# Gated cross-attention and FFN block in raw Bass: merged constant loads, a shorter start with TensorE warm-up, and the FFN tail moved one step later in the pipeline

A Trainium2 kernel in raw Bass, reviewed for correctness before it was run.

## The reference

~~~python
import numpy as np
import jax
import jax.numpy as jnp
def _softmax(x, axis=-1):
    return jax.nn.softmax(x, axis=axis)
def _gelu(x):
    return jax.nn.gelu(x, approximate=True)
def _silu(x):
    return jax.nn.silu(x)
def _sigmoid(x):
    return jax.nn.sigmoid(x)
def _layernorm(x, axis=-1, eps=1e-05):
    m = jnp.mean(x, axis=axis, keepdims=True)
    v = jnp.var(x, axis=axis, keepdims=True)
    return (x - m) / jnp.sqrt(v + eps)
def _scatter_add(tgt, idx, src, axis=0):
    return tgt.at[idx].add(src)
def _segment_sum(src, seg, n):
    return jax.ops.segment_sum(src, seg, n)
kernel_name = 'mk_flamingo_gated_d1_seqx_r4_bf30a1'
def setup_inputs(seed: int=0):
    np.random.seed(seed)
    _w = jnp.asarray
    def _rec_inputs():
        import jax
        import jax.numpy as jnp
        _rk = jax.random.key(seed)
        x = -0.0003929 + 0.9999 * jax.random.normal(jax.random.fold_in(_rk, 1), (16, 128, 256), jnp.float32)
        _lenS = 128 - jax.random.randint(jax.random.fold_in(_rk, 7), (16,), 0, max(1, 128 // 4) + 1, jnp.int32)
        _lenS2 = 128 - jax.random.randint(jax.random.fold_in(_rk, 8), (16,), 0, max(1, 128 // 4) + 1, jnp.int32)
        _ctx_1024P = jax.random.normal(jax.random.fold_in(_rk, 11), (16, 16, 256), jnp.float32)
        _ctx_1024c = jax.random.dirichlet(jax.random.fold_in(_rk, 511), 0.3 * jnp.ones((16,), jnp.float32), (16, 128))
        _ctx_1024t = jnp.einsum('bsk,bkd->bsd', _ctx_1024c, _ctx_1024P)
        _ctx_1024t = _ctx_1024t * jax.lax.rsqrt(jnp.mean(jnp.square(_ctx_1024t)) + 1e-12) * 0.953939
        ctx_1024 = 2.81802e-05 + 1.00001 * (_ctx_1024t + 0.3 * jax.random.normal(jax.random.fold_in(_rk, 611), (16, 128, 256), jnp.float32))
        _g = jax.random.normal(jax.random.fold_in(_rk, 9001), (2, 1), jnp.float32)
        _g = jnp.sign(_g) * jnp.maximum(jnp.abs(_g), 1.0) + (_g == 0) * 1.0
        g_xattn = _g[0]
        g_ffn = _g[1]
        return (x, ctx_1024, g_xattn, g_ffn)
    x, ctx_1024, g_xattn, g_ffn = _rec_inputs()
    def _L0_xattn_setup():
        import jax, jax.numpy as jnp
        import numpy as np
        WINDOW_SIZE = 20
        NEG_BIG = -100000000.0
        def band_mask(S):
            idx = jnp.arange(S)
            return jnp.where(jnp.abs(idx[:, None] - idx[None, :]) <= WINDOW_SIZE, 0.0, NEG_BIG).astype(jnp.float32)
        key = jax.random.key(seed)
        k1, k2, k3, k4 = jax.random.split(key, 4)
        B, S, Dq, Dk = (8, 512, 256, 256)
        queries = jax.random.normal(k1, (B, S, Dq), dtype=jnp.float32)
        keys = jax.random.normal(k2, (B, S, Dk), dtype=jnp.float32)
        lim = 1.0 / np.sqrt(Dk)
        W_reduce = jax.random.uniform(k3, (Dq, Dk), jnp.float32, -lim, lim)
        b_reduce = jax.random.uniform(k4, (Dq,), jnp.float32, -lim, lim)
        return {'queries': queries, 'keys': keys, 'W_reduce': W_reduce, 'b_reduce': b_reduce}
    _L0_xattn_all = _L0_xattn_setup()
    _L0_xattn_in = {k: v for k, v in _L0_xattn_all.items() if k in ('W_reduce', 'b_reduce')}
    del _L0_xattn_all
    def _L0_ffn_setup():
        import jax, jax.numpy as jnp
        import numpy as np
        FEATURES = 256
        D_IN = 256
        def fp8_gemm_optimized(x, input_scale, kernel, kernel_scale):
            s_in = input_scale[0]
            s_k = kernel_scale[0]
            x_q = (x.astype(jnp.float32) / s_in).astype(jnp.float8_e4m3fn)
            k_q = (kernel.astype(jnp.float32) / s_k).astype(jnp.float8_e4m3fn)
            y = jnp.dot(x_q.astype(jnp.float32), k_q.astype(jnp.float32), preferred_element_type=jnp.float32)
            return y * (s_in * s_k)
        key = jax.random.key(seed)
        kx, kk, kb = jax.random.split(key, 3)
        x = jax.random.normal(kx, (4, 2048, D_IN), dtype=jnp.float32)
        limit = np.sqrt(6.0 / (D_IN + FEATURES)).astype(np.float32)
        kernel = jax.random.uniform(kk, (D_IN, FEATURES), dtype=jnp.float32, minval=-limit, maxval=limit).astype(jnp.bfloat16)
        input_scale = jnp.ones((1,), dtype=jnp.float32)
        kernel_scale = jnp.ones((1,), dtype=jnp.float32)
        bias = jnp.zeros((FEATURES,), dtype=jnp.bfloat16)
        return {'x': x, 'kernel': kernel, 'input_scale': input_scale, 'kernel_scale': kernel_scale, 'bias': bias}
    _L0_ffn_all = _L0_ffn_setup()
    _L0_ffn_in = {k: v for k, v in _L0_ffn_all.items() if k in ('kernel', 'input_scale', 'kernel_scale', 'bias')}
    del _L0_ffn_all
    return {'x': x, 'ctx_1024': ctx_1024, 'g_xattn': g_xattn, 'g_ffn': g_ffn, 'L0_xattn_W_reduce': _L0_xattn_in['W_reduce'], 'L0_xattn_b_reduce': _L0_xattn_in['b_reduce'], 'L0_ffn_kernel': _L0_ffn_in['kernel'], 'L0_ffn_input_scale': _L0_ffn_in['input_scale'], 'L0_ffn_kernel_scale': _L0_ffn_in['kernel_scale'], 'L0_ffn_bias': _L0_ffn_in['bias']}
def reference(x, ctx_1024, g_xattn, g_ffn, L0_xattn_W_reduce, L0_xattn_b_reduce, L0_ffn_kernel, L0_ffn_input_scale, L0_ffn_kernel_scale, L0_ffn_bias):
    import jax
    import jax.numpy as jnp
    def _L0_xattn_ref(queries, keys, W_reduce, b_reduce):
        import jax, jax.numpy as jnp
        import numpy as np
        WINDOW_SIZE = 20
        NEG_BIG = -100000000.0
        def band_mask(S):
            idx = jnp.arange(S)
            return jnp.where(jnp.abs(idx[:, None] - idx[None, :]) <= WINDOW_SIZE, 0.0, NEG_BIG).astype(jnp.float32)
        values = keys
        keys_r = jnp.einsum('bkd,qd->bkq', keys, W_reduce) + b_reduce
        sims = jnp.einsum('bqd,bkd->bqk', queries, keys_r)
        sims = sims + band_mask(queries.shape[1])
        weights = jax.nn.softmax(sims, axis=-1)
        return jnp.einsum('bqk,bkd->bqd', weights, values)
    def _L0_ffn_ref(x, kernel, input_scale, kernel_scale, bias):
        import jax, jax.numpy as jnp
        import numpy as np
        FEATURES = 256
        D_IN = 256
        def fp8_gemm_optimized(x, input_scale, kernel, kernel_scale):
            s_in = input_scale[0]
            s_k = kernel_scale[0]
            x_q = (x.astype(jnp.float32) / s_in).astype(jnp.float8_e4m3fn)
            k_q = (kernel.astype(jnp.float32) / s_k).astype(jnp.float8_e4m3fn)
            y = jnp.dot(x_q.astype(jnp.float32), k_q.astype(jnp.float32), preferred_element_type=jnp.float32)
            return y * (s_in * s_k)
        dtype = jnp.bfloat16
        x = x.astype(dtype)
        orig_shape = x.shape
        x2 = x.reshape(-1, x.shape[-1])
        y = fp8_gemm_optimized(x2, input_scale, kernel, kernel_scale)
        y = y.astype(dtype) + bias
        return y.reshape(orig_shape[:-1] + (FEATURES,))
    x = x + jnp.tanh(g_xattn[0]) * _L0_xattn_ref(_layernorm(x, axis=-1), ctx_1024, L0_xattn_W_reduce, L0_xattn_b_reduce)
    x = x + jnp.tanh(g_ffn[0]) * _L0_ffn_ref(_layernorm(x, axis=-1), L0_ffn_kernel, L0_ffn_input_scale, L0_ffn_kernel_scale, L0_ffn_bias)
    return x
_drawn_inputs = setup_inputs
def setup_inputs(seed=0):
    import zlib
    import numpy as np
    out = dict(_drawn_inputs(seed))
    spreads = {'L0_ffn_bias': (0.0, 0.1)}
    factors = {}
    for name, (base, spread) in spreads.items():
        noise = np.random.default_rng([zlib.crc32(name.encode()), seed]).standard_normal(out[name].shape)
        drawn = base * np.exp(spread * noise) if base else spread * noise
        out[name] = jnp.asarray(drawn.astype(out[name].dtype))
    for name, factor in factors.items():
        out[name] = (out[name] * factor).astype(out[name].dtype)
    return out
~~~

## The kernel before

This version passed the check below.

~~~python
from contextlib import ExitStack
import concourse.bass as bass
from concourse import mybir
F32 = mybir.dt.float32
BF16 = mybir.dt.bfloat16
FP8 = mybir.dt.float8e4
I32 = mybir.dt.int32
ALU = mybir.AluOpType
ACT = mybir.ActivationFunctionType
P = 128
WINDOW = 20
EPS = 1e-5
OUTSIDE = 1e30
ROUND_4_BITS = 1.5 * 2.0 ** 20
E4M3_LEAST_NORMAL = 2.0 ** -6
E4M3_LARGEST = 448.0
def flamingo_block(nc, x, x_t, ctx, ctx_t, w_t, b_col, b_row, w_ffn, bias_ffn, scalars, out):
    D = 256
    DC = D // P
    PAIR = 2 * D
    PAIRS = x.shape[1] // PAIR
    NB = 2
    assert x.shape[0] == P and PAIRS >= 8 and PAIRS % 2 == 0
    with ExitStack() as stack:
        def sb(name, shape, dt=F32):
            return stack.enter_context(nc.sbuf_tensor(name, shape, dt))
        def bank(name, shape, dt=F32):
            return stack.enter_context(nc.psum_tensor(name, shape, dt))
        def sem(name):
            return stack.enter_context(nc.semaphore(name))
        x_sb = sb("x_sb", [P, PAIRS * PAIR])
        ctx_sb = sb("ctx_sb", [P, PAIRS * PAIR])
        ctxt_sb = sb("ctxt_sb", [P, PAIRS * PAIR])
        xt_sb = sb("xt_sb", [P, 2, DC, NB, P])
        keys_sb = sb("keys_sb", [P, 2, DC, NB, P])
        neg_sb = sb("neg_sb", [P, 2, NB, P])
        probs_sb = sb("probs_sb", [P, 2, NB, P])
        probst_sb = sb("probst_sb", [P, 2, NB, P])
        normed_sb = sb("normed_sb", [P, 2, NB, DC, P], BF16)
        quant_sb = sb("quant_sb", [P, 2, NB, DC, P], FP8)
        wide_sb = sb("wide_sb", [P, 2, NB, DC, P], BF16)
        y_sb = sb("y_sb", [P, 2, NB, D], BF16)
        negmin_sb = sb("negmin_sb", [P, 2, NB])
        rowsum_sb = sb("rowsum_sb", [P, 2, NB])
        recip_sb = sb("recip_sb", [P, 2, NB])
        gate_sb = sb("gate_sb", [P, 2, NB])
        bn1_sb = sb("bn1_sb", [P, 2, NB, 6])
        mv1_sb = sb("mv1_sb", [P, 2, NB, 2])
        var1_sb = sb("var1_sb", [P, 2, NB])
        rstd1_sb = sb("rstd1_sb", [P, 2, NB])
        bn2_sb = sb("bn2_sb", [P, 2, NB, 6])
        mv2_sb = sb("mv2_sb", [P, 2, NB, 2])
        var2_sb = sb("var2_sb", [P, 2, NB])
        negmean2_sb = sb("negmean2_sb", [P, 2, NB])
        rstd2_sb = sb("rstd2_sb", [P, 2, NB])
        w_sb = sb("w_sb", [P, DC, D])
        wc_sb = sb("wc_sb", [P, DC, D])
        wstat_sb = sb("wstat_sb", [P, DC + 1, 6])
        wmean_sb = sb("wmean_sb", [P, DC + 1, 2])
        bcol_sb = sb("bcol_sb", [P, DC])
        brow_sb = sb("brow_sb", [P, D])
        bc_sb = sb("bc_sb", [P, DC])
        wf_sb = sb("wf_sb", [P, DC * D], BF16)
        wq_sb = sb("wq_sb", [P, DC, D], BF16)
        bias_sb = sb("bias_sb", [P, NB, D], BF16)
        scal_sb = sb("scal_sb", [P, 4])
        tanh_sb = sb("tanh_sb", [P, 2])
        inv_sb = sb("inv_sb", [P, 2])
        prod_sb = sb("prod_sb", [P, 1])
        half_sb = sb("half_sb", [P, NB])
        band_sb = sb("band_sb", [P, P])
        ident_sb = sb("ident_sb", [P, P])
        identb_sb = sb("identb_sb", [P, P], BF16)
        r_u = sb("r_u", [P, PAIR])
        r_m = sb("r_m", [P, PAIR])
        r_q = sb("r_q", [P, PAIR])
        keys_ps = bank("keys_ps", [P, DC, NB * P])
        scores_ps = [bank(f"scores_ps{h}", [P, 512]) for h in range(NB)]
        probst_ps = bank("probst_ps", [P, 4, P])
        attn_ps = [bank(f"attn_ps{h}", [P, 512]) for h in range(NB)]
        normedt_ps = bank("normedt_ps", [P, 2 * NB, DC, P], BF16)
        ffn_ps = bank("ffn_ps", [P, NB, D])
        x_landed = [sem("x_landed0"), sem("x_landed1")]
        xt_landed = [sem("xt_landed0"), sem("xt_landed1")]
        ctx_landed = [sem("ctx_landed0"), sem("ctx_landed1")]
        ctxt_landed = [sem("ctxt_landed0"), sem("ctxt_landed1")]
        w_landed = sem("w_landed")
        b_landed = sem("b_landed")
        scalars_landed = sem("scalars_landed")
        ffn_landed = sem("ffn_landed")
        stored = sem("stored")
        pool_step = sem("pool_step")
        consts_made = sem("consts_made")
        tanh_made = sem("tanh_made")
        inv_made = sem("inv_made")
        w_centred = sem("w_centred")
        dve_step = sem("dve_step")
        wq_made = sem("wq_made")
        keys_done = sem("keys_done")
        keys_copied = sem("keys_copied")
        scores_done = sem("scores_done")
        masked = sem("masked")
        probs_done = sem("probs_done")
        probst_done = sem("probst_done")
        probst_copied = sem("probst_copied")
        attn_done = sem("attn_done")
        recip_done = sem("recip_done")
        gate_done = sem("gate_done")
        resid_done = sem("resid_done")
        bn1_done = sem("bn1_done")
        stats1_done = sem("stats1_done")
        var1_done = sem("var1_done")
        rstd1_done = sem("rstd1_done")
        bn2_done = sem("bn2_done")
        stats2_done = sem("stats2_done")
        var2_done = sem("var2_done")
        rstd2_done = sem("rstd2_done")
        normed = sem("normed")
        normedt_done = sem("normedt_done")
        quantized = sem("quantized")
        ffn_done = sem("ffn_done")
        y_copied = sem("y_copied")
        y_biased = sem("y_biased")
        result_done = sem("result_done")
        block = stack.enter_context(nc.Block())
        def landed_count(p, parity):
            return (p - parity) * 8 + 16
        def run(engine, step, first, last, lo, hi):
            for i in range(first, lo):
                step(i, i % 2)
            for i in range(lo, hi, 2):
                step(i, lo % 2, full=True)
                step(i + 1, (lo + 1) % 2, full=True)
            for i in range(hi, last + 1):
                step(i, i % 2)
        def cols(p, start, size):
            return bass.ds(p * PAIR + start, size)
        @block.sync
        def _(sp):
            def load(p, parity, first=False):
                for dst, src, landed in ((ctxt_sb, ctx_t, ctxt_landed), (x_sb, x, x_landed), (ctx_sb, ctx, ctx_landed)):
                    if not first:
                        sp.wait_ge(landed[parity], landed_count(p - 2, parity))
                    sp.dma_start(dst[:, cols(p, 0, PAIR)], src[:, cols(p, 0, PAIR)]).then_inc(landed[parity], 16)
                    if dst is ctxt_sb:
                        if not first:
                            sp.wait_ge(scores_done, (p - 2) * NB + NB)
                        sp.dma_start(xt_sb[:, parity].rearrange("p c b r -> p (c b r)"),
                                     x_t[:, cols(p, 0, PAIR)]).then_inc(xt_landed[parity], 16)
            def store(p):
                sp.wait_ge(result_done, p * NB + NB)
                sp.dma_start(out[:, cols(p, 0, PAIR)], x_sb[:, cols(p, 0, PAIR)]).then_inc(stored, 16)
            def step(i, parity, full=False):
                if full or i + 2 < PAIRS:
                    load(i + 2, parity)
                if full or i >= 2:
                    store(i - 2)
            sp.dma_start(w_sb[:, :, :].rearrange("p c o -> p (c o)"), w_t).then_inc(w_landed, 16)
            load(0, 0, first=True)
            load(1, 1, first=True)
            run(sp, step, 0, PAIRS + 1, 2, 6)
            sp.wait_ge(stored, 16 * PAIRS)
        @block.gpsimd
        def _(pool):
            made = [0]
            def link(ins):
                made[0] += 1
                ins.then_inc(pool_step, 1)
                pool.wait_ge(pool_step, made[0])
            link(nc.gpsimd.memset(ident_sb[:, :], 0.0))
            link(nc.gpsimd.affine_select(out=ident_sb[:, :], in_=ident_sb[:, :], compare_op=ALU.not_equal, fill=1.0,
                                         base=0, pattern=[[-1, P]], channel_multiplier=1))
            link(nc.gpsimd.memset(half_sb[:, :], -0.5))
            link(nc.gpsimd.memset(band_sb[:, :], 0.0))
            link(nc.gpsimd.affine_select(out=band_sb[:, :], in_=band_sb[:, :], compare_op=ALU.is_ge, fill=OUTSIDE,
                                         base=WINDOW, pattern=[[-1, P]], channel_multiplier=1))
            link(nc.gpsimd.affine_select(out=band_sb[:, :], in_=band_sb[:, :], compare_op=ALU.is_ge, fill=OUTSIDE,
                                         base=WINDOW, pattern=[[1, P]], channel_multiplier=-1))
            nc.gpsimd.tensor_copy(identb_sb[:, :], ident_sb[:, :]).then_inc(consts_made, 1)
            def rstd1(p, s):
                pool.wait_ge(stats1_done, p * NB + NB)
                nc.gpsimd.tensor_scalar(var1_sb[:, s, :], mv1_sb[:, s, :, 1], 1.0, EPS,
                                        ALU.mult, ALU.add).then_inc(var1_done, 1)
                pool.wait_ge(var1_done, p + 1)
                nc.gpsimd.tensor_tensor(rstd1_sb[:, s, :], var1_sb[:, s, :], half_sb[:, :],
                                        ALU.pow).then_inc(rstd1_done, 1)
            def norm2(p, s):
                pool.wait_ge(stats2_done, p * NB + NB)
                nc.gpsimd.tensor_scalar(var2_sb[:, s, :], mv2_sb[:, s, :, 1], 1.0, EPS,
                                        ALU.mult, ALU.add).then_inc(var2_done, 1)
                nc.gpsimd.tensor_scalar(negmean2_sb[:, s, :], mv2_sb[:, s, :, 0], -1.0, 0.0,
                                        ALU.mult, ALU.add).then_inc(var2_done, 1)
                pool.wait_ge(var2_done, p * 2 + 2)
                nc.gpsimd.tensor_tensor(rstd2_sb[:, s, :], var2_sb[:, s, :], half_sb[:, :],
                                        ALU.pow).then_inc(rstd2_done, 1)
                pool.wait_ge(rstd2_done, p + 1)
                for h in range(NB):
                    nc.gpsimd.tensor_scalar(normed_sb[:, s, h].rearrange("p c r -> p (c r)"), x_sb[:, cols(p, h * D, D)],
                                            negmean2_sb[:, s, h:h + 1], rstd2_sb[:, s, h:h + 1],
                                            ALU.add, ALU.mult).then_inc(normed, 1)
            def step(i, parity, full=False):
                if full or 0 <= i - 1 < PAIRS:
                    norm2(i - 1, 1 - parity)
                if full or i + 1 < PAIRS:
                    rstd1(i + 1, 1 - parity)
            rstd1(0, 0)
            run(pool, step, 0, PAIRS, 2, 6)
        @block.scalar
        def _(act):
            act.dma_start(scal_sb[:, :], scalars.partition_broadcast(P)).then_inc(scalars_landed, 16)
            act.dma_start(bcol_sb[:, :], b_col).then_inc(b_landed, 16)
            act.dma_start(brow_sb[:, :], b_row.partition_broadcast(P)).then_inc(b_landed, 16)
            act.dma_start(wf_sb[:, :], w_ffn).then_inc(ffn_landed, 16)
            for h in range(NB):
                act.dma_start(bias_sb[:, h, :], bias_ffn.partition_broadcast(P)).then_inc(ffn_landed, 16)
            act.wait_ge(scalars_landed, 16)
            nc.scalar.activation(tanh_sb[:, :], scal_sb[:, 0:2], ACT.Tanh).then_inc(tanh_made, 1)
            def copy_keys(p, s):
                act.wait_ge(keys_done, p + 1)
                for c in range(DC):
                    ins = nc.scalar.activation(keys_sb[:, s, c].rearrange("p b k -> p (b k)"), keys_ps[:, c, :],
                                               ACT.Identity, bias=bc_sb[:, c:c + 1])
                ins.then_inc(keys_copied, 1)
            def softmax(p, s):
                for h in range(NB):
                    act.wait_ge(masked, p * NB + h + 1)
                    nc.scalar.activation(probs_sb[:, s, h], neg_sb[:, s, h], ACT.Exp, bias=negmin_sb[:, s, h:h + 1],
                                         scale=-1.0, accum_out=rowsum_sb[:, s, h:h + 1]).then_inc(probs_done, 1)
            def copy_probst(p, s):
                act.wait_ge(probst_done, p + 1)
                nc.scalar.copy(probst_sb[:, s], probst_ps[:, 0:NB, :]).then_inc(probst_copied, 1)
            def quantize(p, s):
                act.wait_ge(normedt_done, p + 1)
                if p is 0:
                    act.wait_ge(inv_made, 1)
                nc.scalar.activation(quant_sb[:, s].rearrange("p b c r -> p (b c r)"),
                                     normedt_ps[:, 0:NB].rearrange("p b c r -> p (b c r)"), ACT.Copy,
                                     scale=inv_sb[:, 0:1], saturate=False).then_inc(quantized, 1)
            def copy_y(p, s):
                act.wait_ge(ffn_done, p + 1)
                nc.scalar.activation(y_sb[:, s], ffn_ps[:, :, :], ACT.Copy, scale=prod_sb[:, 0:1]).then_inc(y_copied, 1)
            def step(i, parity, full=False):
                if full or i < PAIRS:
                    softmax(i, parity)
                if full or i >= 2:
                    copy_y(i - 2, parity)
                if full or i < PAIRS:
                    copy_probst(i, parity)
                if full or i + 1 < PAIRS:
                    copy_keys(i + 1, 1 - parity)
                if full or 0 <= i - 1 < PAIRS:
                    quantize(i - 1, 1 - parity)
            act.wait_ge(w_centred, 1)
            copy_keys(0, 0)
            run(act, step, 0, PAIRS + 1, 2, 6)
        @block.vector
        def _(dve):
            made = [0]
            def link(ins):
                made[0] += 1
                ins.then_inc(dve_step, 1)
                dve.wait_ge(dve_step, made[0])
            def centre_weights():
                dve.wait_ge(w_landed, 16)
                for c in range(DC):
                    nc.vector.bn_stats(wstat_sb[:, c, :], w_sb[:, c, :])
                dve.wait_ge(b_landed, 32)
                link(nc.vector.bn_stats(wstat_sb[:, DC, :], brow_sb[:, :]))
                for c in range(DC + 1):
                    ins = nc.vector.bn_aggr(wmean_sb[:, c, :], wstat_sb[:, c, :])
                link(ins)
                for c in range(DC):
                    nc.vector.tensor_scalar(wc_sb[:, c, :], w_sb[:, c, :], wmean_sb[:, c, 0:1], -1.0,
                                            ALU.subtract, ALU.mult)
                nc.vector.tensor_scalar(bc_sb[:, :], bcol_sb[:, :], wmean_sb[:, DC, 0:1], -1.0,
                                        ALU.subtract, ALU.mult).then_inc(w_centred, 1)
            def scales():
                dve.wait_ge(scalars_landed, 16)
                nc.vector.tensor_scalar(prod_sb[:, :], scal_sb[:, 2:3], scal_sb[:, 3:4], None, ALU.mult)
                link(nc.vector.reciprocal(inv_sb[:, :], scal_sb[:, 2:4]))
            def round_e4m3fn(dst, src, scale):
                link(nc.vector.tensor_scalar(r_u[:, :], src, scale, None, ALU.mult))
                link(nc.vector.tensor_scalar(r_m[:, :].bitcast(I32), r_u[:, :].bitcast(I32), 0x7F800000, None,
                                             ALU.bitwise_and))
                link(nc.vector.tensor_scalar(r_m[:, :], r_m[:, :], E4M3_LEAST_NORMAL, ROUND_4_BITS, ALU.max, ALU.mult))
                link(nc.vector.tensor_tensor(r_q[:, :], r_u[:, :], r_m[:, :], ALU.add))
                link(nc.vector.tensor_tensor(r_q[:, :], r_q[:, :], r_m[:, :], ALU.subtract))
                link(nc.vector.tensor_tensor(r_u[:, :], r_q[:, :], r_q[:, :], ALU.mult))
                link(nc.vector.tensor_scalar(r_u[:, :], r_u[:, :], E4M3_LARGEST ** 2, 3e38, ALU.is_gt, ALU.mult))
                link(nc.vector.tensor_tensor(r_u[:, :], r_u[:, :], r_u[:, :], ALU.add))
                link(nc.vector.tensor_tensor(r_u[:, :], r_u[:, :], r_u[:, :], ALU.subtract))
                return nc.vector.tensor_tensor(dst, r_q[:, :], r_u[:, :], ALU.add)
            def bn1(p, s, h):
                if h == 0:
                    dve.wait_ge(x_landed[s], landed_count(p, s))
                nc.vector.bn_stats(bn1_sb[:, s, h, :], x_sb[:, cols(p, h * D, D)]).then_inc(bn1_done, 1)
            def aggr1(p, s):
                dve.wait_ge(bn1_done, p * NB + NB)
                for h in range(NB):
                    nc.vector.bn_aggr(mv1_sb[:, s, h, :], bn1_sb[:, s, h, :]).then_inc(stats1_done, 1)
            def mask(p, s):
                dve.wait_ge(rstd1_done, p + 1)
                for h in range(NB):
                    dve.wait_ge(scores_done, p * NB + h + 1)
                    nc.vector.tensor_tensor_reduce(neg_sb[:, s, h], scores_ps[h][:, 0:P], band_sb[:, :],
                                                   rstd1_sb[:, s, h:h + 1], 3e38, ALU.add, ALU.min,
                                                   negmin_sb[:, s, h:h + 1]).then_inc(masked, 1)
            def residual(p, s):
                dve.wait_ge(gate_done, p + 1)
                for h in range(NB):
                    dve.wait_ge(attn_done, p * NB + h + 1)
                    xs = x_sb[:, cols(p, h * D, D)]
                    nc.vector.scalar_tensor_tensor(out=xs, in0=attn_ps[h][:, 0:D], scalar=gate_sb[:, s, h:h + 1], in1=xs,
                                                   op0=ALU.mult, op1=ALU.add).then_inc(resid_done, 1)
            def bn2(p, s):
                for h in range(NB):
                    dve.wait_ge(resid_done, p * NB + h + 1)
                    nc.vector.bn_stats(bn2_sb[:, s, h, :], x_sb[:, cols(p, h * D, D)]).then_inc(bn2_done, 1)
            def aggr2(p, s):
                dve.wait_ge(bn2_done, p * NB + NB)
                for h in range(NB):
                    nc.vector.bn_aggr(mv2_sb[:, s, h, :], bn2_sb[:, s, h, :]).then_inc(stats2_done, 1)
            def reciprocal(p, s):
                dve.wait_ge(probs_done, p * NB + NB)
                nc.vector.reciprocal(recip_sb[:, s, :], rowsum_sb[:, s, :]).then_inc(recip_done, 1)
            def gate(p, s):
                dve.wait_ge(recip_done, p + 1)
                nc.vector.tensor_scalar(gate_sb[:, s, :], recip_sb[:, s, :], tanh_sb[:, 0:1], None,
                                        ALU.mult).then_inc(gate_done, 1)
            def add_bias(p, s):
                dve.wait_ge(y_copied, p + 1)
                nc.vector.tensor_tensor(y_sb[:, s], y_sb[:, s], bias_sb[:, :, :], ALU.add).then_inc(y_biased, 1)
            def result(p, s):
                dve.wait_ge(y_biased, p + 1)
                for h in range(NB):
                    xs = x_sb[:, cols(p, h * D, D)]
                    nc.vector.scalar_tensor_tensor(out=xs, in0=y_sb[:, s, h], scalar=tanh_sb[:, 1:2], in1=xs,
                                                   op0=ALU.mult, op1=ALU.add).then_inc(result_done, 1)
            def step(i, parity, full=False):
                other = 1 - parity
                if full or 0 <= i - 1 < PAIRS:
                    residual(i - 1, other)
                if full or i < PAIRS:
                    mask(i, parity)
                if full or 0 <= i - 1 < PAIRS:
                    bn2(i - 1, other)
                if full or i + 1 < PAIRS:
                    bn1(i + 1, other, 0)
                if full or 0 <= i - 1 < PAIRS:
                    aggr2(i - 1, other)
                if full or i + 1 < PAIRS:
                    bn1(i + 1, other, 1)
                if full or i < PAIRS:
                    reciprocal(i, parity)
                if full or i + 1 < PAIRS:
                    aggr1(i + 1, other)
                if full or i < PAIRS:
                    gate(i, parity)
                if full or i >= 2:
                    add_bias(i - 2, parity)
                    result(i - 2, parity)
                if i is 0:
                    dve.wait_ge(ffn_landed, 48)
                    round_e4m3fn(wq_sb[:, :, :].rearrange("p c f -> p (c f)"), wf_sb[:, :],
                                 inv_sb[:, 1:2]).then_inc(wq_made, 1)
            centre_weights()
            scales()
            nc.vector.memset(r_u[:, 0:1], 0.0).then_inc(inv_made, 1)
            bn1(0, 0, 0)
            bn1(0, 0, 1)
            aggr1(0, 0)
            dve.wait_ge(tanh_made, 1)
            dve.wait_ge(consts_made, 1)
            run(dve, step, 0, PAIRS + 1, 2, 6)
        @block.tensor
        def _(pe):
            def keys(p, s, o):
                if o == 0:
                    pe.wait_ge(ctxt_landed[s], landed_count(p, s))
                    if p is not 0:
                        pe.wait_ge(keys_copied, p)
                for c in range(DC):
                    ins = nc.tensor.matmul(keys_ps[:, o, :], wc_sb[:, c, o * P:(o + 1) * P],
                                           ctxt_sb[:, cols(p, c * NB * P, NB * P)],
                                           start=(c == 0), stop=(c == DC - 1))
                if o == DC - 1:
                    ins.then_inc(keys_done, 1)
            def scores(p, s):
                pe.wait_ge(xt_landed[s], landed_count(p, s))
                pe.wait_ge(keys_copied, p + 1)
                if p is not 0:
                    pe.wait_ge(masked, p * NB)
                for h in range(NB):
                    for c in range(DC):
                        ins = nc.tensor.matmul(scores_ps[h][:, 0:P], xt_sb[:, s, c, h, :], keys_sb[:, s, c, h, :],
                                               start=(c == 0), stop=(c == DC - 1))
                    ins.then_inc(scores_done, 1)
            def transpose_probs(p, s):
                pe.wait_ge(probs_done, p * NB + NB)
                if p is not 0:
                    pe.wait_ge(probst_copied, p)
                for h in range(NB):
                    ins = nc.tensor.transpose(probst_ps[:, h, :], probs_sb[:, s, h], ident_sb[:, :])
                ins.then_inc(probst_done, 1)
            def attend(p, s):
                pe.wait_ge(ctx_landed[s], landed_count(p, s))
                pe.wait_ge(probst_copied, p + 1)
                if p is not 0:
                    pe.wait_ge(resid_done, p * NB)
                for h in range(NB):
                    nc.tensor.matmul(attn_ps[h][:, 0:D], probst_sb[:, s, h], ctx_sb[:, cols(p, h * D, D)],
                                     start=True, stop=True).then_inc(attn_done, 1)
            def transpose_normed(p, s):
                pe.wait_ge(normed, p * NB + NB)
                if p is not 0:
                    pe.wait_ge(quantized, p)
                for h in range(NB):
                    for c in range(DC):
                        ins = nc.tensor.transpose(normedt_ps[:, h, c, :], normed_sb[:, s, h, c, :], identb_sb[:, :])
                ins.then_inc(normedt_done, 1)
            def ffn(p, s):
                pe.wait_ge(quantized, p + 1)
                if p is 0:
                    pe.wait_ge(wq_made, 1)
                else:
                    pe.wait_ge(y_copied, p)
                for h in range(NB):
                    for c in range(DC):
                        ins = nc.tensor.matmul(ffn_ps[:, h, :], quant_sb[:, s, h, c, :], wq_sb[:, c, :],
                                               start=(c == 0), stop=(c == DC - 1))
                ins.then_inc(ffn_done, 1)
            def step(i, parity, full=False):
                if full or i < PAIRS:
                    scores(i, parity)
                if full or i >= 2:
                    ffn(i - 2, parity)
                if full or i + 1 < PAIRS:
                    keys(i + 1, 1 - parity, 0)
                if full or i < PAIRS:
                    transpose_probs(i, parity)
                if full or i + 1 < PAIRS:
                    keys(i + 1, 1 - parity, 1)
                if full or i < PAIRS:
                    attend(i, parity)
                if full or 0 <= i - 1 < PAIRS:
                    transpose_normed(i - 1, 1 - parity)
            pe.wait_ge(w_centred, 1)
            for o in range(DC):
                keys(0, 0, o)
            pe.wait_ge(consts_made, 1)
            run(pe, step, 0, PAIRS + 1, 2, 6)
def kernel(x, ctx_1024, g_xattn, g_ffn, L0_xattn_W_reduce, L0_xattn_b_reduce, L0_ffn_kernel, L0_ffn_input_scale,
           L0_ffn_kernel_scale, L0_ffn_bias):
    import numpy as np
    import concourse.bacc as bacc
    from concourse.bass_utils import run_bass_kernel_spmd
    x, ctx, w, wf = (np.asarray(a) for a in (x, ctx_1024, L0_xattn_W_reduce, L0_ffn_kernel))
    B, S, D = x.shape
    chunks = D // P
    def rows(a):
        return np.ascontiguousarray(a.transpose(1, 0, 2).reshape(S, B * D))
    def features(a):
        return np.ascontiguousarray(a.reshape(B // 2, 2, S, chunks, P).transpose(4, 0, 3, 1, 2).reshape(P, B * D))
    arrays = {
        "x": rows(x),
        "x_t": features(x),
        "ctx": rows(ctx),
        "ctx_t": features(ctx),
        "w_t": np.ascontiguousarray(w.T.reshape(chunks, P, D).transpose(1, 0, 2).reshape(P, chunks * D)),
        "b_col": np.ascontiguousarray(np.asarray(L0_xattn_b_reduce).reshape(chunks, P).T),
        "b_row": np.asarray(L0_xattn_b_reduce),
        "w_ffn": np.ascontiguousarray(wf.reshape(chunks, P, D).transpose(1, 0, 2).reshape(P, chunks * D)),
        "bias_ffn": np.asarray(L0_ffn_bias),
        "scalars": np.concatenate([np.asarray(a) for a in (g_xattn, g_ffn, L0_ffn_input_scale, L0_ffn_kernel_scale)]),
    }
    nc = bacc.Bacc("TRN2", target_bir_lowering=False, num_devices=1)
    args = [nc.dram_tensor(f"in_{name}", a.shape, mybir.dt.from_np(a.dtype), kind="ExternalInput").ap()
            for name, a in arrays.items()]
    out = nc.dram_tensor("out", (S, B * D), F32, kind="ExternalOutput").ap()
    flamingo_block(nc, *args, out)
    r = run_bass_kernel_spmd(nc, [{f"in_{name}": a for name, a in arrays.items()}], core_ids=[0])
    got = r.results[0]["out"]
    return np.ascontiguousarray(got.reshape(S, B, D).transpose(1, 0, 2))
~~~

## The change

The change shortens the start-up and relaxes the steady-state pipeline. The six small loads on the ScalarE queue become two host-packed arrays, `small` and `ffn_consts`, loaded from the sync queue. The Exp table is preloaded, and TensorE runs zero matmuls while weights arrive. Weight and bias centring signal separately, so the first keys matmul can start after half of the weights. The normalised transpose, quantisation, bias add, residual and store each move later by a step, and the FFN weight rounding is split over two steps with bf16 intermediates.

~~~diff
--- before.py
+++ after.py
@@ -13,9 +13,10 @@
 OUTSIDE = 1e30
 ROUND_4_BITS = 1.5 * 2.0 ** 20
 E4M3_LEAST_NORMAL = 2.0 ** -6
 E4M3_LARGEST = 448.0
-def flamingo_block(nc, x, x_t, ctx, ctx_t, w_t, b_col, b_row, w_ffn, bias_ffn, scalars, out):
+WARM_UP = 8
+def flamingo_block(nc, x, x_t, ctx, ctx_t, w_t, small, ffn_consts, out):
     D = 256
     DC = D // P
     PAIR = 2 * D
     PAIRS = x.shape[1] // PAIR
@@ -56,15 +57,17 @@
         w_sb = sb("w_sb", [P, DC, D])
         wc_sb = sb("wc_sb", [P, DC, D])
         wstat_sb = sb("wstat_sb", [P, DC + 1, 6])
         wmean_sb = sb("wmean_sb", [P, DC + 1, 2])
-        bcol_sb = sb("bcol_sb", [P, DC])
-        brow_sb = sb("brow_sb", [P, D])
+        small_sb = sb("small_sb", [P, 4 + DC + D])
+        scal_sb = small_sb[:, 0:4]
+        bcol_sb = small_sb[:, 4:4 + DC]
+        brow_sb = small_sb[:, 4 + DC:4 + DC + D]
         bc_sb = sb("bc_sb", [P, DC])
-        wf_sb = sb("wf_sb", [P, DC * D], BF16)
+        ffnc_sb = sb("ffnc_sb", [P, (DC + NB) * D], BF16)
+        wf_sb = ffnc_sb[:, 0:DC * D]
+        bias_sb = ffnc_sb[:, DC * D:(DC + NB) * D].rearrange("p (b f) -> p b f", b=NB)
         wq_sb = sb("wq_sb", [P, DC, D], BF16)
-        bias_sb = sb("bias_sb", [P, NB, D], BF16)
-        scal_sb = sb("scal_sb", [P, 4])
         tanh_sb = sb("tanh_sb", [P, 2])
         inv_sb = sb("inv_sb", [P, 2])
         prod_sb = sb("prod_sb", [P, 1])
         half_sb = sb("half_sb", [P, NB])
@@ -72,9 +75,11 @@
         ident_sb = sb("ident_sb", [P, P])
         identb_sb = sb("identb_sb", [P, P], BF16)
         r_u = sb("r_u", [P, PAIR])
         r_m = sb("r_m", [P, PAIR])
-        r_q = sb("r_q", [P, PAIR])
+        r_q = sb("r_q", [P, PAIR], BF16)
+        r_c = sb("r_c", [P, PAIR], BF16)
+        warm_sb = sb("warm_sb", [P, PAIR], BF16)
         keys_ps = bank("keys_ps", [P, DC, NB * P])
         scores_ps = [bank(f"scores_ps{h}", [P, 512]) for h in range(NB)]
         probst_ps = bank("probst_ps", [P, 4, P])
         attn_ps = [bank(f"attn_ps{h}", [P, 512]) for h in range(NB)]
@@ -84,17 +89,18 @@
         xt_landed = [sem("xt_landed0"), sem("xt_landed1")]
         ctx_landed = [sem("ctx_landed0"), sem("ctx_landed1")]
         ctxt_landed = [sem("ctxt_landed0"), sem("ctxt_landed1")]
         w_landed = sem("w_landed")
-        b_landed = sem("b_landed")
-        scalars_landed = sem("scalars_landed")
+        small_landed = sem("small_landed")
         ffn_landed = sem("ffn_landed")
         stored = sem("stored")
         pool_step = sem("pool_step")
         consts_made = sem("consts_made")
         tanh_made = sem("tanh_made")
-        inv_made = sem("inv_made")
+        scales_made = sem("scales_made")
         w_centred = sem("w_centred")
+        b_centred = sem("b_centred")
+        zeros_made = sem("zeros_made")
         dve_step = sem("dve_step")
         wq_made = sem("wq_made")
         keys_done = sem("keys_done")
         keys_copied = sem("keys_copied")
@@ -152,14 +158,16 @@
                 sp.dma_start(out[:, cols(p, 0, PAIR)], x_sb[:, cols(p, 0, PAIR)]).then_inc(stored, 16)
             def step(i, parity, full=False):
                 if full or i + 2 < PAIRS:
                     load(i + 2, parity)
-                if full or i >= 2:
-                    store(i - 2)
+                if full or i >= 3:
+                    store(i - 3)
             sp.dma_start(w_sb[:, :, :].rearrange("p c o -> p (c o)"), w_t).then_inc(w_landed, 16)
+            sp.dma_start(small_sb[:, :], small).then_inc(small_landed, 16)
             load(0, 0, first=True)
+            sp.dma_start(ffnc_sb[:, :], ffn_consts).then_inc(ffn_landed, 16)
             load(1, 1, first=True)
-            run(sp, step, 0, PAIRS + 1, 2, 6)
+            run(sp, step, 0, PAIRS + 2, 3, 5)
             sp.wait_ge(stored, 16 * PAIRS)
         @block.gpsimd
         def _(pool):
             made = [0]
@@ -206,15 +214,10 @@
             rstd1(0, 0)
             run(pool, step, 0, PAIRS, 2, 6)
         @block.scalar
         def _(act):
-            act.dma_start(scal_sb[:, :], scalars.partition_broadcast(P)).then_inc(scalars_landed, 16)
-            act.dma_start(bcol_sb[:, :], b_col).then_inc(b_landed, 16)
-            act.dma_start(brow_sb[:, :], b_row.partition_broadcast(P)).then_inc(b_landed, 16)
-            act.dma_start(wf_sb[:, :], w_ffn).then_inc(ffn_landed, 16)
-            for h in range(NB):
-                act.dma_start(bias_sb[:, h, :], bias_ffn.partition_broadcast(P)).then_inc(ffn_landed, 16)
-            act.wait_ge(scalars_landed, 16)
+            nc.scalar.preload_act_table(ACT.Exp)
+            act.wait_ge(small_landed, 16)
             nc.scalar.activation(tanh_sb[:, :], scal_sb[:, 0:2], ACT.Tanh).then_inc(tanh_made, 1)
             def copy_keys(p, s):
                 act.wait_ge(keys_done, p + 1)
                 for c in range(DC):
@@ -231,27 +234,29 @@
                 nc.scalar.copy(probst_sb[:, s], probst_ps[:, 0:NB, :]).then_inc(probst_copied, 1)
             def quantize(p, s):
                 act.wait_ge(normedt_done, p + 1)
                 if p is 0:
-                    act.wait_ge(inv_made, 1)
+                    act.wait_ge(scales_made, 2)
                 nc.scalar.activation(quant_sb[:, s].rearrange("p b c r -> p (b c r)"),
                                      normedt_ps[:, 0:NB].rearrange("p b c r -> p (b c r)"), ACT.Copy,
                                      scale=inv_sb[:, 0:1], saturate=False).then_inc(quantized, 1)
             def copy_y(p, s):
                 act.wait_ge(ffn_done, p + 1)
+                if p >= 2:
+                    act.wait_ge(result_done, (p - 1) * NB)
                 nc.scalar.activation(y_sb[:, s], ffn_ps[:, :, :], ACT.Copy, scale=prod_sb[:, 0:1]).then_inc(y_copied, 1)
             def step(i, parity, full=False):
                 if full or i < PAIRS:
                     softmax(i, parity)
                 if full or i >= 2:
+                    quantize(i - 2, parity)
+                if full or i < PAIRS:
+                    copy_probst(i, parity)
+                if full or i + 1 < PAIRS:
+                    copy_keys(i + 1, 1 - parity)
+                if full or i >= 2:
                     copy_y(i - 2, parity)
-                if full or i < PAIRS:
-                    copy_probst(i, parity)
-                if full or i + 1 < PAIRS:
-                    copy_keys(i + 1, 1 - parity)
-                if full or 0 <= i - 1 < PAIRS:
-                    quantize(i - 1, 1 - parity)
-            act.wait_ge(w_centred, 1)
+            act.wait_ge(b_centred, 1)
             copy_keys(0, 0)
             run(act, step, 0, PAIRS + 1, 2, 6)
         @block.vector
         def _(dve):
@@ -262,35 +267,41 @@
                 dve.wait_ge(dve_step, made[0])
             def centre_weights():
                 dve.wait_ge(w_landed, 16)
                 for c in range(DC):
-                    nc.vector.bn_stats(wstat_sb[:, c, :], w_sb[:, c, :])
-                dve.wait_ge(b_landed, 32)
-                link(nc.vector.bn_stats(wstat_sb[:, DC, :], brow_sb[:, :]))
-                for c in range(DC + 1):
+                    ins = nc.vector.bn_stats(wstat_sb[:, c, :], w_sb[:, c, :])
+                link(ins)
+                for c in range(DC):
                     ins = nc.vector.bn_aggr(wmean_sb[:, c, :], wstat_sb[:, c, :])
                 link(ins)
                 for c in range(DC):
                     nc.vector.tensor_scalar(wc_sb[:, c, :], w_sb[:, c, :], wmean_sb[:, c, 0:1], -1.0,
-                                            ALU.subtract, ALU.mult)
-                nc.vector.tensor_scalar(bc_sb[:, :], bcol_sb[:, :], wmean_sb[:, DC, 0:1], -1.0,
-                                        ALU.subtract, ALU.mult).then_inc(w_centred, 1)
+                                            ALU.subtract, ALU.mult).then_inc(w_centred, 1)
+            def centre_bias():
+                dve.wait_ge(small_landed, 16)
+                link(nc.vector.bn_stats(wstat_sb[:, DC, :], brow_sb))
+                link(nc.vector.bn_aggr(wmean_sb[:, DC, :], wstat_sb[:, DC, :]))
+                nc.vector.tensor_scalar(bc_sb[:, :], bcol_sb, wmean_sb[:, DC, 0:1], -1.0,
+                                        ALU.subtract, ALU.mult).then_inc(b_centred, 1)
             def scales():
-                dve.wait_ge(scalars_landed, 16)
-                nc.vector.tensor_scalar(prod_sb[:, :], scal_sb[:, 2:3], scal_sb[:, 3:4], None, ALU.mult)
-                link(nc.vector.reciprocal(inv_sb[:, :], scal_sb[:, 2:4]))
-            def round_e4m3fn(dst, src, scale):
-                link(nc.vector.tensor_scalar(r_u[:, :], src, scale, None, ALU.mult))
+                nc.vector.tensor_scalar(prod_sb[:, :], scal_sb[:, 2:3], scal_sb[:, 3:4], None,
+                                        ALU.mult).then_inc(scales_made, 1)
+                nc.vector.reciprocal(inv_sb[:, :], scal_sb[:, 2:4]).then_inc(scales_made, 1)
+            def round_weights():
+                dve.wait_ge(ffn_landed, 16)
+                dve.wait_ge(scales_made, 2)
+                link(nc.vector.tensor_scalar(r_u[:, :], wf_sb, inv_sb[:, 1:2], None, ALU.mult))
                 link(nc.vector.tensor_scalar(r_m[:, :].bitcast(I32), r_u[:, :].bitcast(I32), 0x7F800000, None,
                                              ALU.bitwise_and))
                 link(nc.vector.tensor_scalar(r_m[:, :], r_m[:, :], E4M3_LEAST_NORMAL, ROUND_4_BITS, ALU.max, ALU.mult))
-                link(nc.vector.tensor_tensor(r_q[:, :], r_u[:, :], r_m[:, :], ALU.add))
-                link(nc.vector.tensor_tensor(r_q[:, :], r_q[:, :], r_m[:, :], ALU.subtract))
-                link(nc.vector.tensor_tensor(r_u[:, :], r_q[:, :], r_q[:, :], ALU.mult))
-                link(nc.vector.tensor_scalar(r_u[:, :], r_u[:, :], E4M3_LARGEST ** 2, 3e38, ALU.is_gt, ALU.mult))
-                link(nc.vector.tensor_tensor(r_u[:, :], r_u[:, :], r_u[:, :], ALU.add))
-                link(nc.vector.tensor_tensor(r_u[:, :], r_u[:, :], r_u[:, :], ALU.subtract))
-                return nc.vector.tensor_tensor(dst, r_q[:, :], r_u[:, :], ALU.add)
+                link(nc.vector.tensor_tensor(r_u[:, :], r_u[:, :], r_m[:, :], ALU.add))
+                link(nc.vector.tensor_tensor(r_q[:, :], r_u[:, :], r_m[:, :], ALU.subtract))
+            def spoil_overflows():
+                link(nc.vector.tensor_scalar(r_c[:, :], r_q[:, :], E4M3_LARGEST, -E4M3_LARGEST, ALU.min, ALU.max))
+                link(nc.vector.tensor_tensor(r_c[:, :], r_q[:, :], r_c[:, :], ALU.subtract))
+                link(nc.vector.tensor_scalar(r_c[:, :], r_c[:, :], 3e38, 0.0, ALU.mult, ALU.mult))
+                nc.vector.tensor_tensor(wq_sb[:, :, :].rearrange("p c f -> p (c f)"), r_q[:, :], r_c[:, :],
+                                        ALU.add).then_inc(wq_made, 1)
             def bn1(p, s, h):
                 if h == 0:
                     dve.wait_ge(x_landed[s], landed_count(p, s))
                 nc.vector.bn_stats(bn1_sb[:, s, h, :], x_sb[:, cols(p, h * D, D)]).then_inc(bn1_done, 1)
@@ -355,32 +366,35 @@
                 if full or i + 1 < PAIRS:
                     aggr1(i + 1, other)
                 if full or i < PAIRS:
                     gate(i, parity)
-                if full or i >= 2:
-                    add_bias(i - 2, parity)
-                    result(i - 2, parity)
+                if full or i >= 3:
+                    add_bias(i - 3, other)
+                    result(i - 3, other)
                 if i is 0:
-                    dve.wait_ge(ffn_landed, 48)
-                    round_e4m3fn(wq_sb[:, :, :].rearrange("p c f -> p (c f)"), wf_sb[:, :],
-                                 inv_sb[:, 1:2]).then_inc(wq_made, 1)
+                    round_weights()
+                if i is 1:
+                    spoil_overflows()
+            nc.vector.memset(warm_sb[:, :].bitcast(F32), 0.0).then_inc(zeros_made, 1)
             centre_weights()
+            centre_bias()
             scales()
-            nc.vector.memset(r_u[:, 0:1], 0.0).then_inc(inv_made, 1)
             bn1(0, 0, 0)
             bn1(0, 0, 1)
             aggr1(0, 0)
             dve.wait_ge(tanh_made, 1)
             dve.wait_ge(consts_made, 1)
-            run(dve, step, 0, PAIRS + 1, 2, 6)
+            run(dve, step, 0, PAIRS + 2, 3, 7)
         @block.tensor
         def _(pe):
             def keys(p, s, o):
                 if o == 0:
                     pe.wait_ge(ctxt_landed[s], landed_count(p, s))
                     if p is not 0:
                         pe.wait_ge(keys_copied, p)
                 for c in range(DC):
+                    if p is 0 and o == 0:
+                        pe.wait_ge(w_centred, c + 1)
                     ins = nc.tensor.matmul(keys_ps[:, o, :], wc_sb[:, c, o * P:(o + 1) * P],
                                            ctxt_sb[:, cols(p, c * NB * P, NB * P)],
                                            start=(c == 0), stop=(c == DC - 1))
                 if o == DC - 1:
@@ -432,20 +446,22 @@
             def step(i, parity, full=False):
                 if full or i < PAIRS:
                     scores(i, parity)
                 if full or i >= 2:
+                    transpose_normed(i - 2, parity)
+                if full or i + 1 < PAIRS:
+                    keys(i + 1, 1 - parity, 0)
+                if full or i < PAIRS:
+                    transpose_probs(i, parity)
+                if full or i + 1 < PAIRS:
+                    keys(i + 1, 1 - parity, 1)
+                if full or i >= 2:
                     ffn(i - 2, parity)
-                if full or i + 1 < PAIRS:
-                    keys(i + 1, 1 - parity, 0)
-                if full or i < PAIRS:
-                    transpose_probs(i, parity)
-                if full or i + 1 < PAIRS:
-                    keys(i + 1, 1 - parity, 1)
                 if full or i < PAIRS:
                     attend(i, parity)
-                if full or 0 <= i - 1 < PAIRS:
-                    transpose_normed(i - 1, 1 - parity)
-            pe.wait_ge(w_centred, 1)
+            pe.wait_ge(zeros_made, 1)
+            for _ in range(WARM_UP):
+                nc.tensor.matmul(attn_ps[0][:, 0:PAIR], warm_sb[:, 0:P], warm_sb[:, :], start=True, stop=True)
             for o in range(DC):
                 keys(0, 0, o)
             pe.wait_ge(consts_made, 1)
             run(pe, step, 0, PAIRS + 1, 2, 6)
@@ -460,19 +476,20 @@
     def rows(a):
         return np.ascontiguousarray(a.transpose(1, 0, 2).reshape(S, B * D))
     def features(a):
         return np.ascontiguousarray(a.reshape(B // 2, 2, S, chunks, P).transpose(4, 0, 3, 1, 2).reshape(P, B * D))
+    def across(a):
+        return np.broadcast_to(np.asarray(a), (P, a.shape[0]))
     arrays = {
         "x": rows(x),
         "x_t": features(x),
         "ctx": rows(ctx),
         "ctx_t": features(ctx),
         "w_t": np.ascontiguousarray(w.T.reshape(chunks, P, D).transpose(1, 0, 2).reshape(P, chunks * D)),
-        "b_col": np.ascontiguousarray(np.asarray(L0_xattn_b_reduce).reshape(chunks, P).T),
-        "b_row": np.asarray(L0_xattn_b_reduce),
-        "w_ffn": np.ascontiguousarray(wf.reshape(chunks, P, D).transpose(1, 0, 2).reshape(P, chunks * D)),
-        "bias_ffn": np.asarray(L0_ffn_bias),
-        "scalars": np.concatenate([np.asarray(a) for a in (g_xattn, g_ffn, L0_ffn_input_scale, L0_ffn_kernel_scale)]),
+        "small": np.concatenate([*(across(a) for a in (g_xattn, g_ffn, L0_ffn_input_scale, L0_ffn_kernel_scale)),
+                                 np.asarray(L0_xattn_b_reduce).reshape(chunks, P).T, across(L0_xattn_b_reduce)], axis=1),
+        "ffn_consts": np.concatenate([wf.reshape(chunks, P, D).transpose(1, 0, 2).reshape(P, chunks * D),
+                                      across(L0_ffn_bias), across(L0_ffn_bias)], axis=1),
     }
     nc = bacc.Bacc("TRN2", target_bir_lowering=False, num_devices=1)
     args = [nc.dram_tensor(f"in_{name}", a.shape, mybir.dt.from_np(a.dtype), kind="ExternalInput").ap()
             for name, a in arrays.items()]
~~~

## The check

The check is the build for the chip, then a run in the instruction-level simulator with its race detector on. The run must end, and the outputs must be finite and agree with the reference within bounds. The ways it can end:

A. it passes
B. a data race: two accesses to the same memory (SBUF, PSUM or DRAM) that nothing orders, a PSUM bank conflict among them
C. a semaphore race: a wait that different increments can meet, or an increment or clear that is not ordered with a wait and can change what the wait sees
D. deadlock or hang: instructions wait on each other for ever, whether the build finds the cycle, the simulator stops, or the run times out
E. NaN or inf turns up in an output or on the way
F. wrong values: finite, but they differ from the reference by more than the check allows
G. a read of memory that was never written or still holds another tile's data, or an access out of bounds
H. the build refuses the kernel: no space, an operand or instruction that the hardware rules do not allow, or a check of the builder such as low-precision accumulation
I. the chip stops the program with an error

## The review, before the run

**Cross-engine order, PAIRS = 8.** In step i the engines run as follows.
- PE: scores(i), transpose_normed(i-2), keys(i+1,0), transpose_probs(i), keys(i+1,1), ffn(i-2), attend(i).
- ACT: softmax(i), quantize(i-2), copy_probst(i), copy_keys(i+1), copy_y(i-2).
- DVE ends its step with add_bias(i-3) and result(i-3).

Each wait points to an earlier step or to an earlier place in the same step. ffn(i-2) needs quantize(i-2), which needs transpose_normed(i-2), which is earlier on PE. add_bias(i-3) needs copy_y(i-3) from ACT step i-1. No cycle was found.

**Trip bounds.**
- DVE `run(dve, step, 0, PAIRS + 2, 3, 7)` covers result(0..7) at steps 3..10. The full steps 3..6 reach bn1(7) at most, and `other` is the parity of i-3.
- SP full steps 3 and 4 issue load(5), load(6), store(0) and store(1). Step 10 issues store(7). Eight stores give 128, which is `16 * PAIRS`.
- PE and ACT run to step 9, so p = 7 is the last FFN on both.

**Reused buffers.**
- `y_sb`: copy_y(p) overwrites what result(p-2) read. `act.wait_ge(result_done, (p - 1) * NB)` asks for 2 at p = 2, exactly result(0)'s two increments. At p = 7 it asks for 12, met by result(5) at DVE step 8, which needs only copy_y(5).
- `normed_sb`: norm2(i-1) overwrites what transpose_normed(i-3) reads in PE step i-1. attend(i-1) follows it on PE, then `attn_done`, residual(i-1), bn2, aggr2, `stats2_done` and Pool. This also holds in the tail: norm2(7) follows attend(7), which follows transpose_normed(5).
- `quant_sb`: quantize(i-2) follows copy_y(i-4) on ACT, which waited for ffn(i-4).
- `normedt_ps` and `ffn_ps` are single. `quantized, p` and `y_copied, p` guard them.
- `x_sb`: result(p) is behind ffn(p), quantize(p) and norm2(p), so Pool's read is over. The store waits on `result_done`.

**Start-up.**
- `wc_sb`: each tensor_scalar increments `w_centred`, and PE waits for c+1 at o = 0. The o = 1 matmuls follow with 2 already seen.
- `bc_sb`: ACT waits on `b_centred`.
- `scal_sb`: ACT waits on `small_landed`. DVE waits for it in `centre_bias`, before `scales`.
- `prod_sb` and `inv_sb`: `scales_made` 2 covers both, and quantize(0) precedes copy_y(0).
- `ffn_landed`: one DMA gives 16, and DVE waits for 16 before reading weights or bias.
- `wq_made`: set at the end of DVE step 1 without needing the FFN. ffn(0) is in PE step 2.

**Warm-up.** DVE's memset is guarded by `zeros_made`. The output is 512 fp32, one bank. The Trainium skill's PSUM page limits a matmul to one bank and has matmul writes land in issue order, so attend(0) safely overwrites `attn_ps[0]`. No other engine reads that bank before `attn_done`. All eight banks remain in use, none added.

**Numerics.** `r_u - r_m` has at most four significant bits, exact in bf16. 448 is exact too. For weights below about 0.108 the clip difference is 0, and 0 * 3e38 * 0 is 0, so no NaN appears. An overflow would become inf * 0 = NaN, as intended. The DVE chain is linked at each dependent step, and `r_q` survives untouched to step 1.

**Host packing.** `small` has 4 + 2 + 256 = 262 columns, matching `small_sb`. `ffn_consts` has 1024 columns, all bf16. The argument order matches the signature.

**Least trusted.**
- `small` is concatenated from a transposed `.T` view and zero-stride broadcasts without `ascontiguousarray`. NumPy will probably return it column-major. A value copy into DRAM is unaffected; a raw-pointer copy would scramble it.
- `warm_sb[:, :].bitcast(F32)` changes element size, where the earlier bitcast did not.
- `preload_act_table` is a new builder call. The ScalarE page of the Trainium skill puts tanh in exp's table set, so the choice of table is sound.

None of these shows a definite fault.

A 0.86, B 0.03, C 0.01, D 0.02, E 0.01, F 0.02, G 0.01, H 0.04, I 0.00.

Forecast: A

## The result

The version passed the check.

## An earlier try

An earlier version of this change failed with a data race:

~~~text
RaceCondition: Single-core race (core 0)
WRITE(y_sb) without proper synchronization with prior op READ(y_sb) which is DVE instruction #157, but this WRITE is only synchronized with DVE instructions through #153.
Prior Instruction I-624 : DVE TensorScalarPtr wait:S[y_biased]>=5 out=[dt.float32@x_sb_set+2048:[[4096, 128], [1, 256]]] in=[dt.bfloat16@y_sb_set:[[1024, 128], [1, 256]], dt.float32@tanh_sb_set+1:[[2, 128], [1, 1]], dt.float32@x_sb_set+2048:[[4096, 128], [1, 256]]] op0=AluOpType.mult reverse0=False op1=AluOpType.add reverse1=False apply_transpose=False is_tensor_scalar_addr=False is_scalar_tensor_tensor=True is_tensor_tensor_scan=False negate_second_output=False  update:S[result_done]++1
Current Instruction I-351 : ACT Activation wait:S[ffn_done]>=7 out=[dt.bfloat16@y_sb_set:[[1024, 128], [1, 512]]] in=[dt.float32@ffn_ps_set:[[512, 128], [1, 512]], 0, dt.float32@prod_sb_set:[[1, 128], [1, 1]], 0] func=ActivationFunctionType.Copy  update:S[y_copied]++1
~~~

From that version to this one:

~~~diff
--- before.py
+++ after.py
@@ -241,6 +241,8 @@
                                      scale=inv_sb[:, 0:1], saturate=False).then_inc(quantized, 1)
             def copy_y(p, s):
                 act.wait_ge(ffn_done, p + 1)
+                if p >= 2:
+                    act.wait_ge(result_done, (p - 1) * NB)
                 nc.scalar.activation(y_sb[:, s], ffn_ps[:, :, :], ACT.Copy, scale=prod_sb[:, 0:1]).then_inc(y_copied, 1)
             def step(i, parity, full=False):
                 if full or i < PAIRS:
~~~

## Why

The earlier try differs from this version by one wait in `copy_y`, and it failed on `y_sb`. So that wait decides the result.

**`y_sb`, two slots.** `copy_y(p)` on ScalarE overwrites the slot that `result(p-2)` on VectorE read. With `PAIRS` = 8, `copy_y(p)` runs in ACT step p+2 and `result(p-2)` now runs at the end of DVE step p+1.

- For p = 2 to 5, ACT step p+2 starts with `softmax(p+2)`, which waits on `masked`. `mask(p+2)` is in DVE step p+2, after `result(p-2)`. The order holds without the new wait.
- For p = 6, ACT step 8 has no softmax. The other path is `ffn_done`, behind `quantize(6)`, `normed` and `stats2_done`. It reaches back only to `aggr2(6)` in DVE step 7. After it in that step come `reciprocal(7)`, `gate(7)`, `add_bias(4)` and `result(4)`.

The report matches. `wait:S[ffn_done]>=7` is p = 6, and `wait:S[y_biased]>=5` with `x_sb_set+2048` is pair 4, first half. If #153 is the second `aggr2(6)`, three instructions follow it and `result(4)` begins at #157, as printed.

`act.wait_ge(result_done, (p - 1) * NB)` closes this. At p = 6 it asks for 10, the two increments each of `result(0)` to `result(4)`. At p = 7 it asks for 12, through `result(5)`; without it the `ffn_done` path reaches back to `aggr2(7)` in DVE step 8, and `add_bias(5)` and `result(5)` come after that (not run). `(p - 2) * NB` would ask for 8 at p = 6 and leave `result(4)` unordered (not run).

**Why the old code needed no such wait.** `result(i - 2)` then ended DVE step i, one step earlier. `aggr2(6)` or the last mask already followed `result(4)`, and `aggr2(7)` followed `result(5)`, so incidental paths covered the tail.

**No new cycle.** `result(4)` needs `copy_y(4)`, in ACT step 6, and `result(5)` needs `copy_y(5)`, in ACT step 7. Both precede their waiters in ACT order. The VectorE work ahead of them, such as `residual(7)`, needs `attend(7)` in PE step 7 and no later `copy_y`.

**`normed_sb`.** `transpose_normed(p-2)` now runs in PE step p, before `attend(p)`. `norm2(p)` is behind `attn_done`, the residual and `stats2_done`, so its overwrite comes after the read. Placing the transpose after `attend` would remove that path.

**Start-up.** `act.wait_ge(scales_made, 2)` covers both `prod_sb` and `inv_sb`. `pe.wait_ge(w_centred, c + 1)` matches one increment per half. The warm-up output is 512 fp32 in `attn_ps[0]`, written by the same engine that later runs `attend(0)`.

**Numerics.** The rounded weights have at most four significant bits, so the bf16 `r_q` holds them exactly. Below 448 the clip difference is 0 and nothing is spoiled. The overflow branch is not exercised, since weights stay below about 0.108 and the scale is 1.

The pass also shows that the host packing of `small` delivered right gates and scales. It hardly tests the bias columns, because `b_reduce` adds the same amount to a query's scores for every key and the softmax cancels it. It does not show whether the concatenated array was row-major. No run removes the other waits one by one.

## On a chip

The simulator pass does not show whether the warm-up pays. The Trainium skill's page on TensorE gives about 427 ns per cold matmul at N = 512, so eight last about 3.4 µs, roughly one free-running activity window; whether the clock has risen by the first keys matmul is not run. Nothing shown gives a result from a chip.

## The review in hindsight

The forecast was right. The deciding step is the `y_sb` bullet: it named the overwritten slot, worked `(p - 1) * NB` out to 2 and to 12, and matched these to the increments of `result`.

The bullet did not ask whether the wait was needed. Following the other paths would have shown that `softmax` covers p = 2 to 5 and that only p = 6 and 7 rest on the new line. The review then put the least trust in host packing and builder calls, while the tightest place in the change was this reuse in the drain steps.

One phrase is loose: `result(5)` "needs only copy_y(5)" leaves out the VectorE work ahead of it in step 8, such as `residual(7)`. That work does not depend on `copy_y(7)`, so the conclusion stands.

## What to carry to other kernels

When a stage moves a step later in a software pipeline, recount for each rotating buffer whether the overwrite still follows the last read. Do the drain steps separately: stages that drop out there take their waits with them, and an order that came for free in the steady state can vanish, as it did for `copy_y(6)`. A direct wait on the reader's semaphore, with its threshold checked at the last trips, does not depend on such incidental paths.
